# Two-layer decoder with cross-attention, recurrent mixing, linear attention and expert layers

A Trainium2 kernel in raw Bass, and a series of changes to it. Each change is traced through the code, then its result is given.

The kernel writes one instruction program per engine and orders the programs only by named semaphores, raised with `then_inc` and awaited with `wait_ge`. Tokens are handled in two halves; generators such as `small_stages(h)` and `linear_stages(h)` yield between steps, so that they can be interleaved with the attention loops `local` and `full`. Eight PSUM banks are shared out by hand: `X, Y, Z` are banks 5, 6 and 7, `full` uses banks 0, 1 and 7 for scores, 2 and 3 for transposed probabilities and 4 for outputs. The vector and scalar engines empty the banks into SBUF buffers, several of which share columns, such as `oT = q1T`. `keep_warm(n)` issues n filler matmuls into `bank[2][:, 0:256]` when the Python flag `alone[0]` is True while the program is built.

## The inputs

The reference program's inputs, by name, type and shape:

~~~text
x: float32 [16, 32, 128]
ctx_1024: float32 [16, 512, 128]
mask_Bx1xSxS2_fk0: float32 [16, 1, 32, 512]
L0_xattn_Wq: float32 [128, 128]
L0_xattn_bq: float32 [128]
L0_xattn_Wk: float32 [128, 128]
L0_xattn_bk: float32 [128]
L0_xattn_Wv: float32 [128, 128]
L0_xattn_bv: float32 [128]
L0_xattn_Wo: float32 [128, 128]
L0_xattn_bo: float32 [128]
L0_attn_w: float32 [128]
L0_attn_u: float32 [128]
L0_attn_mix_k: float32 [128]
L0_attn_mix_v: float32 [128]
L0_attn_mix_r: float32 [128]
L0_attn_Wk: float32 [128, 128]
L0_attn_Wv: float32 [128, 128]
L0_attn_Wr: float32 [128, 128]
L0_attn_Wo: float32 [128, 128]
L0_ffn_routing_W: float32 [8, 128]
L0_ffn_expert_bias: float32 [8]
L0_ffn_sW1: float32 [128, 64]
L0_ffn_sb1: float32 [64]
L0_ffn_sW2: float32 [64, 128]
L0_ffn_sb2: float32 [128]
L0_ffn_rW1: float32 [8, 128, 64]
L0_ffn_rb1: float32 [8, 64]
L0_ffn_rW2: float32 [8, 64, 128]
L0_ffn_rb2: float32 [8, 128]
L1_xattn_Wq: float32 [128, 128]
L1_xattn_bq: float32 [128]
L1_xattn_Wk: float32 [128, 128]
L1_xattn_bk: float32 [128]
L1_xattn_Wv: float32 [128, 128]
L1_xattn_bv: float32 [128]
L1_xattn_Wo: float32 [128, 128]
L1_xattn_bo: float32 [128]
L1_attn_gamma1: float32 [128]
L1_attn_beta1: float32 [128]
L1_attn_wq: float32 [128, 16, 8]
L1_attn_wk: float32 [128, 16, 8]
L1_attn_wv: float32 [128, 16, 8]
L1_attn_wo: float32 [16, 8, 128]
L1_attn_w1: float32 [128, 512]
L1_attn_b1: float32 [512]
L1_attn_w2: float32 [512, 128]
L1_attn_b2: float32 [128]
L1_ffn_Wg: float32 [128, 16]
L1_ffn_bg: float32 [16]
L1_ffn_W1: float32 [16, 128, 512]
L1_ffn_b1: float32 [16, 512]
L1_ffn_W2: float32 [16, 512, 128]
L1_ffn_b2: float32 [16, 128]
~~~

## The kernel

This version passes the check below. Parts that the changes do not touch are left out, as marked.

~~~python
from contextlib import ExitStack
import numpy as np
import concourse.bass as bass
from concourse import mybir
F32 = mybir.dt.float32
ALU = mybir.AluOpType
ACT = mybir.ActivationFunctionType
AX_X = mybir.AxisListType.X
P = 128
BATCH, SEQ, D = 16, 32, 128
TOK = BATCH * SEQ
TT = TOK // P
KEYS = 512
CTX = BATCH * KEYS
HEADS, HD = 16, 8
GROUPS = 4
LOCAL = KEYS // SEQ
KT = KEYS // P
HB, HT, HTOK = BATCH // 2, TT // 2, TOK // 2
UNITS = HB * GROUPS
E0, H0 = 8, 64
E1, H1 = 16, 512
CAP = TOK // E1
SLOTS = E1 * CAP
FF = 512
QSCALE = float(1.0 / np.sqrt(np.float32(HD)))
MASK_BIG = 1e15
NEG_STATE = -1e30
STAB = 0.001
EPS_OUTER, EPS_INNER = 1e-5, 1e-6
EARLY = [("ident", 128), ("bq0", 1), ("bk0", 1), ("bv0", 1), ("wq0", 128), ("wk0", 128), ("wk1", 128), ("bk1", 1),
         ("headsum", 64), ("own8", 8), ("wv0", 512), ("wo0", 128), ("bo0", 128)]
LATE = [("rk", 128), ("rv", 128), ("rr", 128), ("ro", 128), ("w", 1), ("u", 1), ("mk", 1), ("mv", 1), ("mr", 1),
        ("route", E0), ("eb", E0), ("sw1", H0), ("sb1", 1), ("rw1", 512), ("rb1", 4), ("rw2", 512), ("sw2", 128),
        ("rb2", 128), ("sb2", 128), ("spread", 512), ("before", E0 * E0),
        ("wq1", 128), ("wv1", 128), ("wo1", 128), ("bq1", 1), ("bv1", 1), ("bo1", 128),
        ("own4", 4), ("rows32", 32), ("heads32", 32),
# ... lines 38 to 40 left out
def width(pack):
    return sum(n for _, n in pack)
# ... lines 43 to 48 left out
PAIRS = 2 * UNITS // 2
LATE_OUT = 3
ROUNDS = PAIRS + LATE_OUT + 1
LINEAR = 2 * (2 * (HB - 1) + LATE_OUT + 3)
class Shifted:
    def __init__(self, tiles):
        self.tiles = tiles
    def __getitem__(self, at):
        return self.tiles[at[1]]
# ... lines 58 to 63 left out
    def join(self):
        self.eng.wait_ge(self.sem, self.n)
    def link(self, ins):
        self.add(ins)
        self.join()
def program(nc, x_d, early_d, late_d, ctx_d, ctok_d, mask_d, w1_d, w2_d, moeb_d, out_d):
    with ExitStack() as stack:
        def sb(name, cols, rows=P):
            return stack.enter_context(nc.sbuf_tensor(name + "_sb", [rows, cols], F32))
        sems = {}
        def sig(name):
            if name not in sems:
                sems[name] = stack.enter_context(nc.semaphore(name))
            return sems[name]
        bank = [stack.enter_context(nc.psum_tensor(f"bank{i}", [P, 512], F32)) for i in range(8)]
        early, late = sb("early", width(EARLY)), sb("late", width(LATE))
        ce, cl = columns(EARLY), columns(LATE)
        def wt(name, rows=P):
            if name in ce:
                return early[0:rows, ce[name][0]:ce[name][1]]
            return late[0:rows, cl[name][0]:cl[name][1]]
# ... lines 85 to 87 left out
        mask = sb("mask", CTX)
        x_tok = sb("x_tok", TOK)
        xb_tok = sb("xb_tok", TOK)
        xn_tok = sb("xn_tok", TOK)
        lnT = sb("lnT", TOK)
# ... lines 93 to 96 left out
        stats, aggr = sb("stats", TT * 6), sb("aggr", TT * 2)
        veps, rstd, minus_half, half = sb("veps", 2 * TT), sb("rstd", 2 * TT), sb("minus_half", 2 * TT), sb("half", TT * E0)
        small = sb("small", 1024)
        def tile(i, n=1, of=work):
            return of[:, 512 * i:512 * (i + n)]
        def tok3(a):
            return a.rearrange("p (t d) -> p t d", t=TT)
        x3, xb3, xn3 = tok3(x_tok[:, :]), tok3(xb_tok[:, :]), tok3(xn_tok[:, :])
        st3, ag3 = stats[:, :].rearrange("p (t k) -> p t k", t=TT), aggr[:, :].rearrange("p (t k) -> p t k", t=TT)
        def over_tiles(row):
            return row.unsqueeze(1).broadcast_to([P, TT, D])
        def cols(h):
            return slice(HTOK * h, HTOK * (h + 1))
        def tiles_of(h):
            return range(HT * h, HT * (h + 1))
# ... lines 112 to 117 left out
        X, Y, Z = bank[5], bank[6], bank[7]
# ... lines 119 to 124 left out
        NE = 4
# ... lines 126 to 129 left out
        TILE_Q = SEQ // KT
# ... lines 131 to 143 left out
        MH = CTX // 2
# ... lines 145 to 149 left out
        hid, at = part(mask, [HTOK] * 5, MH + MH // 2)
        (cfT, fc0, fc1), at = part(mask, [HTOK, HT * E0 * E0, HT * E0 * E0], at)
        cfT = cfT[0:E0, :]
        fr = [small[:, 100 + HT * E0 * i:100 + HT * E0 * (i + 1)] for i in range(10)]
        qc = [work[:, P * b:P * (b + 1)] for b in range(BATCH)]
        QC_HEAD = 2
        SB = (0, 1, 7)
        NS, NT, NSC, NPT = len(SB), 2, 4, 8
        q1T = tile(15)
        sc = [tile(4 + i) for i in range(NSC - 1)] + [spare[:, :]]
        pt = [tile(7 + i) for i in range(NPT)]
        rsum, rinv, smin = small[:, 640:704], small[:, 704:768], small[:, 768:832]
        oT = q1T
        vkey = v1[:, :].rearrange("p (b k f) -> p b k f", b=BATCH, k=KT)
        (qp, att, qk, rden, kp_tok, add1, res4, g2), at = part(mask, [HTOK] * 8, 0)
# ... lines 165 to 174 left out
        HS = SLOTS // 2
        YB = (6, 4, 7, 3)
        OB = (0, 1, 2, 5)
        RE = HT * E1
# ... lines 179 to 181 left out
        PIECES = (0, 2, 4, 8, 12, BATCH)
        PRE = 2
        MIDDLE = HB - PRE
        PROJ = [(kind, b) for h in range(2) for kind in "kv" for b in range(HB * h, HB * (h + 1))]
        LAST = PRE + 2 * MIDDLE + HB + 1
# ... lines 187 to 191 left out
        BY_DVE = (1, 4, 7)
# ... lines 193 to 215 left out
        STAGES = 15
        def finish(stages):
            for _ in stages:
                pass
# ... lines 220 to 261 left out
        def _(pool):
            g = nc.gpsimd
            pool.memset(q1T, 0.0).then_inc(sig("blank_ready"), 1)
            pool.memset(minus_half[:, :], -0.5).then_inc(sig("half_ready"), 1)
            pool.memset(half[:, :], 0.5).then_inc(sig("half_ready"), 1)
            pool.wait_ge(sig("half_ready"), 2)
            norms = [0]
            def inverse_std(tiles, extra=False):
                norms[0] += 1
                pool.wait_ge(sig("ln_var"), norms[0])
# ... lines 272 to 283 left out
            def queries(h):
# ... lines 285 to 288 left out
                for lo, hi in ((0, QC_HEAD), (QC_HEAD, HB)):
                    n, at = hi - lo, HB * h + lo
                    qv = q1T[:, SEQ * at:SEQ * (at + n)].rearrange("p (b q) -> p b q", b=n)
                    own = wt("own4").unsqueeze(1).unsqueeze(3).broadcast_to([P, n, 4, SEQ])
                    out = work[:, P * at:P * (at + n)].rearrange("p (b j q) -> p b j q", b=n, j=4)
                    g.tensor_tensor(out, qv.unsqueeze(2).broadcast_to([P, n, 4, SEQ]), own, ALU.mult)\
                        .then_inc(sig("qc_ready"), 1)
            def full(second, first):
                for w in range(PAIRS + 1):
                    if w % (PAIRS // 2) == 0 and w < PAIRS:
                        queries(2 * w // PAIRS)
                    beside(2 * w, second, first)
                    beside(2 * w + 1, second, first)
            def small_stages(h):
# ... lines 303 to 329 left out
                pool.wait_ge(sig("softplus_ready"), h + 1)
                g.tensor_tensor(fr[6], fr[5], half[:, 0:HT * E0], ALU.pow).then_inc(sig("act_ready"), 1)
                yield
                yield
# ... lines 334 to 342 left out
            def linear_stages(h):
                yield
                yield
                yield
                inverse_std(tiles_of(h), extra=True)
                yield
                for _ in range(6):
                    yield
                inverse_std(tiles_of(h))
                g.tensor_tensor(res4, x_tok[:, cols(h)], add1, ALU.add).then_inc(sig("res_ready"), 1)
                yield
                for _ in range(3):
                    yield
                inverse_std(tiles_of(h))
                yield
# ... lines 358 to 366 left out
        def _(act):
# ... lines 368 to 374 left out
            def projection():
                i = nproj[0]
                nproj[0] += 1
                if taker(i)[0] != "proj_out":
                    return
                kind, b = PROJ[i]
                act.wait_ge(sig("proj_done"), i + 1)
                src = bank[3 + i % 2][:, :]
                dst = (k1 if kind == "k" else v1)[:, KEYS * b:KEYS * (b + 1)]
                if kind == "k":
                    s.activation(dst, src, ACT.Identity, bias=wt("bk1")).then_inc(sig("proj_out"), 1)
                else:
                    s.copy(dst, src).then_inc(sig("proj_out"), 1)
# ... lines 388 to 469 left out
            def full(second, first):
                for w in range(PAIRS + 1):
                    for i in range(2):
                        u = 2 * w + i
                        if w < PAIRS:
                            act.wait_ge(sig("s1_min"), u + 1)
                            s.activation(sc[u % NSC], sc[u % NSC], ACT.Exp, bias=smin[:, u:u + 1], scale=-1.0,
                                         accum_out=rsum[:, u:u + 1]).then_inc(sig("p1_ready"), 1)
                        j = u - 2
                        if j >= 0 and copied(j)[0] == "pT_act":
                            act.wait_ge(sig("pT_ps"), j + 1)
                            if j >= NPT:
                                act.wait_ge(sig("o1_ready"), (j - NPT) // GROUPS + 1)
                            s.copy(pt[j % NPT], bank[2 + j % NT][:, :]).then_inc(sig("pT_act"), 1)
                        beside(u, second, first)
            def linear_stages(h):
# ... lines 486 to 492 left out
                act.wait_ge(sig("vtok_ps"), h + 1)
                if not h:
                    act.wait_ge(sig("vb_ready"), 1)
                for b in range(4):
                    at = 512 + P * b
                    s.activation(vb[:, at:at + P], vtok(h, 1), ACT.Identity, scale=wt("batchof")[:, b:b + 1])\
                        .then_inc(sig("vb2_ready"), 1)
                yield
                yield
# ... lines 502 to 527 left out
            act.wait_ge(sig("blank_ready"), 1)
            s.activation(wexp, q1T[:, 0:1], ACT.Exp).then_inc(sig("table_in"), 1)
            act.wait_ge(sig("early_in"), 16)
            act.wait_ge(sig("table_in"), 1)
# ... lines 532 to 548 left out
        def _(dve):
# ... lines 550 to 552 left out
            def statistics(src3, tiles, eps, extra=None):
                for t in tiles:
                    ch.add(v.bn_stats(st3[:, t, :], src3[:, t, :]))
                ch.join()
                for t in tiles:
                    ch.add(v.bn_aggr(ag3[:, t, :], st3[:, t, :]))
                ch.join()
                ts = slice(tiles.start, tiles.stop)
                if extra is None:
                    v.tensor_scalar(veps[:, ts], ag3[:, ts, 1], eps, None, ALU.add).then_inc(sig("ln_var"), 1)
                else:
                    second = slice(TT + tiles.start, TT + tiles.stop)
                    ch.link(v.tensor_scalar(veps[:, ts], ag3[:, ts, 1], eps, None, ALU.add))
                    ch.link(v.reciprocal(veps[:, second], veps[:, ts]))
                    ch.link(v.tensor_tensor(veps[:, second], veps[:, second], ag3[:, ts, 1], ALU.mult))
                    v.tensor_scalar(veps[:, second], veps[:, second], extra, None, ALU.add).then_inc(sig("ln_var"), 1)
                norms[0] += 1
            def normalize(src3, tiles, dst3=None):
                if dst3 is None:
                    dst3 = xn3
                    dve.wait_ge(sig("ln_rstd"), norms[0])
                    for t in tiles:
                        v.tensor_scalar(dst3[:, t, :], src3[:, t, :], ag3[:, t, 0:1], rstd[:, t:t + 1],
                                        ALU.subtract, ALU.mult).then_inc(sig("xn_ready"), 1)
                    ready[0] += len(tiles)
                else:
                    dve.wait_ge(sig("ln_rstd"), norms[0])
                    first, second = (rstd[:, k + tiles.start:k + tiles.stop] for k in (0, TT))
                    ch.link(v.tensor_tensor(second, second, first, ALU.mult))
                    for t in tiles:
                        v.tensor_scalar(xn3[:, t, :], src3[:, t, :], ag3[:, t, 0:1], rstd[:, TT + t:TT + t + 1],
                                        ALU.subtract, ALU.mult).then_inc(sig("xn_ready"), 1)
                    ready[0] += len(tiles)
                    for t in tiles:
                        ch.add(v.tensor_scalar(dst3[:, t, :], src3[:, t, :], ag3[:, t, 0:1], rstd[:, t:t + 1],
                                               ALU.subtract, ALU.mult))
                    ch.join()
            def residual(src, base, c):
                v.tensor_tensor(x_tok[:, c], src, base, ALU.add).then_inc(sig("x_new"), 1)
                xver[0] += 1
                dve.wait_ge(sig("x_new"), xver[0])
# ... lines 594 to 627 left out
                if h:
                    for i in range(LAST, len(PROJ)):
                        if taker(i)[0] == "proj_out_dve":
                            kind, b = PROJ[i]
                            dve.wait_ge(sig("proj_done"), i + 1)
                            src, k = bank[3 + i % 2][:, :], slice(KEYS * b, KEYS * (b + 1))
                            if kind == "k":
                                v.tensor_scalar(k1[:, k], src, wt("bk1"), None, ALU.add).then_inc(sig("proj_out_dve"), 1)
                            else:
                                v.tensor_copy(v1[:, k], src).then_inc(sig("proj_out_dve"), 1)
                        advance(stages, pace(step))
                        step += 1
            def small_stages(h):
                tiles, c = tiles_of(h), cols(h)
                yield
                dve.wait_ge(sig("xo_ps"), 3 * h + 1)
                dve.wait_ge(sig("xb_ready"), (1, 3)[h])
                residual(Y[:, 0:HTOK], xb_tok[:, c], c)
                statistics(x3, tiles, EPS_OUTER)
                yield
                normalize(x3, tiles)
                yield
                dve.wait_ge(sig("late_in"), 16)
                dve.wait_ge(sig("edges_ready"), 6 * h + 6)
                if h == 0:
                    dve.wait_ge(sig("wexp_raw"), 1)
                    ch.link(v.tensor_scalar(wexp, wexp, -1.0, None, ALU.mult))
                ch.link(v.memset(now(dec33), 0.0))
                ch.link(v.tensor_scalar(now(dec33), now(dec33), wexp, None, ALU.add))
                yield
                dve.wait_ge(sig("lnT_ready"), (2, 5)[h])
                ch.link(v.tensor_tensor(bs(dx), now(ln33), prev(ln33), ALU.subtract))
                for dst, mix in ((xk, "mk"), (xv, "mv"), (xr, "mr")):
                    v.scalar_tensor_tensor(bs(dst), bs(dx), wt(mix), prev(ln33), ALU.mult, ALU.add).then_inc(sig("mix_ready"), 1)
                yield
# ... lines 663 to 680 left out
                dve.wait_ge(sig("ab_exp"), h + 1)
                ch.add(v.tensor_tensor(bs(den), bs(ab[:, 0:HTOK]), prev(q33), ALU.mult))
                ch.link(v.tensor_tensor_scan(p33, A33, Bv33, 0.0, ALU.mult, ALU.add))
                yield
                ch.add(v.tensor_tensor(den, den, ab[:, HTOK:2 * HTOK], ALU.add))
                ch.link(v.tensor_tensor(bs(num), bs(ab[:, 0:HTOK]), prev(p33), ALU.mult))
                dve.wait_ge(sig("er_ready"), h + 1)
                dve.wait_ge(sig("bonus_ready"), h + 1)
                ch.add(v.scalar_tensor_tensor(den, er, 1.0, den, ALU.add, ALU.mult))
                ch.link(v.tensor_tensor(num, num, t_bv, ALU.add))
                yield
                ch.link(v.reciprocal(den, den))
                v.tensor_tensor(num, num, den, ALU.mult).then_inc(sig("rw_ready"), 1)
                yield
                yield
                yield
                dve.wait_ge(sig("xo_ps"), 3 * h + 2)
                residual(Y[:, 0:HTOK], x_tok[:, c], c)
                statistics(x3, tiles, EPS_OUTER)
                yield
                normalize(x3, tiles)
                yield
                yield
                e3 = lambda a: a.rearrange("p (t e) -> p t e", e=E0)
                logit, mag, ex, wl, lw, sp, av, t0, t1, cf = fr
                dve.wait_ge(sig("route_ps"), h + 1)
                eb = wt("eb").unsqueeze(1).broadcast_to([P, HT, E0])
                ch.link(v.tensor_tensor(e3(logit), e3(Y[:, 0:HT * E0]), eb, ALU.add))
                v.scalar_tensor_tensor(mag, logit, -1.0, logit, ALU.mult, ALU.max).then_inc(sig("abs_ready"), 1)
                dve.wait_ge(sig("e_ready"), h + 1)
                v.tensor_scalar(wl, ex, 1.0, None, ALU.add).then_inc(sig("w_ready"), 1)
                dve.wait_ge(sig("w_ready"), h + 1)
                ch.link(v.tensor_scalar(t0, wl, -1.0, 1e-30, ALU.add, ALU.max))
                ch.link(v.reciprocal(t0, t0))
                ch.add(v.scalar_tensor_tensor(t1, wl, 1.0, ex, ALU.is_equal, ALU.mult))
                ch.link(v.tensor_tensor(t0, t0, ex, ALU.mult))
                yield
                dve.wait_ge(sig("ln_ready"), h + 1)
                ch.link(v.tensor_tensor(t0, t0, lw, ALU.mult))
                ch.link(v.tensor_tensor(t0, t0, t1, ALU.add))
                v.scalar_tensor_tensor(sp, logit, 0.0, t0, ALU.max, ALU.add).then_inc(sig("softplus_ready"), 1)
                yield
                dve.wait_ge(sig("act_ready"), h + 1)
                pair = [P, HT, E0, E0]
                f4 = [a.rearrange("p (t e j) -> p t e j", t=HT, e=E0) for a in (fc0, fc1)]
                a_j, a_e = e3(av).unsqueeze(2).broadcast_to(pair), e3(av).unsqueeze(3).broadcast_to(pair)
                ch.add(v.tensor_tensor(f4[0], a_j, a_e, ALU.is_gt))
                ch.link(v.tensor_tensor(f4[1], a_j, a_e, ALU.is_equal))
                before = wt("before").unsqueeze(1).broadcast_to([P, HT, E0 * E0])
                f3 = fc1.rearrange("p (t k) -> p t k", t=HT)
                yield
                ch.link(v.tensor_tensor(f3, f3, before, ALU.mult))
                ch.link(v.tensor_tensor(fc0, fc0, fc1, ALU.add))
                ch.link(v.tensor_reduce(t1, fc0.rearrange("p (k j) -> p k j", j=E0), AX_X, ALU.add))
                v.scalar_tensor_tensor(cf, t1, 1.5, av, ALU.is_lt, ALU.mult).then_inc(sig("cf_ready"), 1)
                yield
                dve.wait_ge(sig("cfT_ps"), h + 1)
                v.tensor_copy(cfT, Y[0:E0, 0:HTOK]).then_inc(sig("cfT_ready"), 1)
                yield
                for n in range(4):
                    dve.wait_ge(sig("spread_ps"), 2 * h + n // 2 + 1)
                    dve.wait_ge(sig("hid_ready"), 5 * h + n + 1)
                    v.tensor_tensor(hid[n], hid[n], (X, Y)[n // 2][:, HTOK * (n % 2):HTOK * (n % 2 + 1)],
                                    ALU.mult).then_inc(sig("hsc_ready"), 1)
                yield
                yield
                dve.wait_ge(sig("xo_ps"), 3 * h + 3)
                dve.wait_ge(sig("xb_ready"), (2, 4)[h])
                residual(Y[:, 0:HTOK], xb_tok[:, c], c)
                statistics(x3, tiles, EPS_OUTER)
                yield
                normalize(x3, tiles)
                yield
                yield
                dve.wait_ge(sig("q1_ps"), h + 1)
                ch.link(v.tensor_scalar(q1T[:, c], Y[:, 0:HTOK], wt("bq1"), -QSCALE, ALU.add, ALU.mult))
                v.tensor_scalar(q1T[:, c], q1T[:, c], 1.0 / MASK_BIG, None, ALU.mult).then_inc(sig("q1_ready"), 1)
                yield
            def take_heads(n):
                dve.wait_ge(sig("o1_ready"), 4 * n + 4)
                o = bank[4][:, :].rearrange("p (b j q) -> p b j q", b=4, j=4)
                t = otmp[:, :].rearrange("p (b j q) -> p b j q", b=4, j=4)
                own_b = wt("own4").unsqueeze(1).unsqueeze(3).broadcast_to([P, 4, 4, SEQ])
                v.tensor_tensor(t, o, own_b, ALU.mult).then_inc(sig("o1_taken"), 1)
                dve.wait_ge(sig("o1_taken"), n + 1)
                ch.link(v.tensor_reduce(oT[:, P * n:P * (n + 1)].rearrange("p (b q) -> p b q", b=4),
                                        t.rearrange("p b j q -> p b q j"), AX_X, ALU.add))
            def full(second, first):
                for w in range(ROUNDS):
                    if w >= 8 + LATE_OUT and (w - 8 - LATE_OUT) % 8 == 0:
                        take_heads((w - 8 - LATE_OUT) // 8)
                    for i in range(2):
                        u = 2 * w + i
                        if w < PAIRS:
                            dve.wait_ge(sig("s1_ready"), u + 1)
                            if u >= NSC:
                                dve.wait_ge(sig("pT_ps"), u - NSC + 1)
                            b = u // GROUPS
                            if u in (0, UNITS, UNITS + UNITS // 2):
                                dve.wait_ge(sig(f"mask_in{u * 2 // UNITS - u // UNITS}"), 64)
                            v.tensor_tensor_reduce(sc[u % NSC], bank[SB[u % NS]][:, :], mask[:, KEYS * b:KEYS * (b + 1)], MASK_BIG,
                                                   3e38, ALU.add, ALU.min, smin[:, u:u + 1]).then_inc(sig("s1_min"), 1)
                    for i in range(2):
                        u = 2 * w + i
                        j = u - 2
                        if 0 <= j < 2 * PAIRS and copied(j)[0] == "pT_dve":
                            dve.wait_ge(sig("pT_ps"), j + 1)
                            if j >= NPT:
                                dve.wait_ge(sig("o1_ready"), (j - NPT) // GROUPS + 1)
                            v.tensor_copy(pt[j % NPT], bank[2 + j % NT][:, :]).then_inc(sig("pT_dve"), 1)
                        if w <= PAIRS:
                            beside(u, second, first)
            def linear_stages(h):
# ... lines 794 to 812 left out
                dve.wait_ge(sig("xb_ready"), 5)
                residual(Y[:, 0:HTOK], xb_tok[:, c], c)
                statistics(x3, tiles, EPS_OUTER, EPS_INNER)
                yield
# ... lines 817 to 843 left out
                dve.wait_ge(sig("ao_ps"), h + 1)
                v.tensor_tensor(add1, over(h)[:, 0:HTOK], xb_tok[:, c], ALU.add).then_inc(sig("add1_ready"), 1)
                dve.wait_ge(sig("add1_ready"), h + 1)
                a3 = add1.rearrange("p (t d) -> p t d", d=D)
# ... lines 848 to 859 left out
                dve.wait_ge(sig("res_ready"), h + 1)
                residual(g2, res4, c)
                yield
                statistics(x3, tiles, EPS_OUTER)
# ... lines 864 to 933 left out
        def _(pe):
            mm = nc.tensor.matmul
            ready, turned = [0], [0]
            def turn_norm(dst, tiles, *waits):
                for name, n in waits:
                    pe.wait_ge(sig(name), n)
                for i, t in enumerate(tiles):
                    ready[0] += 1
                    pe.wait_ge(sig("xn_ready"), ready[0])
                    last = nc.tensor.transpose(dst[:, P * i:P * (i + 1)], xn3[:, t, :], wt("ident"))
                last.then_inc(sig("lnT_ps"), 1)
                turned[0] += 1
            def wait_norm():
                pe.wait_ge(sig("lnT_ready"), turned[0])
            def project_tokens(dst, srcT, w, tiles=HT):
                for t in range(tiles):
                    last = mm(dst[:, P * t:P * (t + 1)], srcT[:, P * t:P * (t + 1)], w, start=True, stop=True)
                return last
# ... lines 952 to 971 left out
            def local(h, stages, pace):
# ... lines 973 to 982 left out
                def probabilities():
                    pe.wait_ge(sig("p0_ready"), h + 1)
                    for k in range(KT):
                        last = nc.tensor.transpose(bank[2][:, P * k:P * (k + 1)], e0[:, P * k:P * (k + 1)], wt("ident"))
                    last.then_inc(sig("p0T_ps"), 1)
                def mixed(c):
# ... lines 989 to 1000 left out
                def values():
                    pe.wait_ge(sig("z_out"), HB * (h + 1))
                    for j in range(4):
                        for n in range(4):
                            head = 4 * n + j
                            last = mm(bank[2][32 * n:32 * n + 32, 0:HTOK], wt("wv0")[:, 32 * head:32 * head + 32], zh[:, head, :],
                                      start=(j == 0), stop=(j == 3), skip_group_check=True)
                    last.then_inc(sig("o0_ps"), 1)
# ... lines 1009 to 1027 left out
                step += 1
                for c in range(HB * h, HB * (h + 1)):
                    mixed(c)
                    if c % HB >= NE - 1:
                        advance(stages, pace(step))
                        step += 1
                projection()
                values()
                if h:
                    while nproj[0] < len(PROJ):
                        projection()
                        advance(stages, pace(step))
                        step += 1
            def small_stages(h):
                tiles, c = tiles_of(h), cols(h)
                pe.wait_ge(sig("o0_ready"), h + 1)
                project_tokens(Y, o0T[:, c], wt("wo0")).then_inc(sig("xo_ps"), 1)
                keep_warm(5)
                yield
                yield
                yield
                turn_norm(X, tiles)
                yield
                yield
                for n, src in enumerate((xk, xv, xr)):
                    pe.wait_ge(sig("mix_ready"), 3 * h + n + 1)
                    if n == 0:
                        wait_norm()
                    dst = (X[:, 0:HTOK], X[:, HTOK:], Y[:, 0:HTOK])[n]
                    mm(dst, wt(("rk", "rv", "rr")[n]), src, start=True, stop=True).then_inc(sig("rkvr_ps"), 1)
                keep_warm(10)
                yield
                yield
                yield
                yield
                yield
                yield
                yield
                pe.wait_ge(sig("rw_ready"), h + 1)
                project_tokens(Y, num, wt("ro")).then_inc(sig("xo_ps"), 1)
                keep_warm(5)
                yield
                yield
                yield
                turn_norm(X, tiles, ("v_out", h + 1))
                yield
                wait_norm()
                for t in range(HT):
                    last = mm(Y[:, E0 * t:E0 * (t + 1)], lnT[:, c][:, P * t:P * (t + 1)], wt("route"), start=True, stop=True)
                last.then_inc(sig("route_ps"), 1)
                def hidden(a, at):
                    for n in range(2):
                        last = mm(a[:, HTOK * n:HTOK * (n + 1)], wt("rw1")[:, P * (at + n):P * (at + n + 1)], lnT[:, c],
                                  start=True, stop=True)
                    last.then_inc(sig("hid_ps"), 1)
                hidden(X, 0)
                yield
                pe.wait_ge(sig("abs_ready"), h + 1)
                hidden(Y, 2)
                keep_warm(2)
                yield
                pe.wait_ge(sig("hid_ready"), 5 * h + 2)
                mm(X[0:H0, 0:HTOK], wt("sw1"), lnT[:, c], start=True, stop=True).then_inc(sig("hid_ps"), 1)
                yield
                yield
                pe.wait_ge(sig("cf_ready"), h + 1)
                pe.wait_ge(sig("hid_ready"), 5 * h + 5)
                cf3 = fr[9].rearrange("p (t e) -> p t e", e=E0)
                for t in range(HT):
                    last = nc.tensor.transpose(Y[0:E0, P * t:P * (t + 1)], cf3[:, t, :], wt("ident"))
                last.then_inc(sig("cfT_ps"), 1)
                keep_warm(1)
                yield
                pe.wait_ge(sig("cfT_ready"), h + 1)
                for n in range(4):
                    last = mm((X, Y)[n // 2][:, HTOK * (n % 2):HTOK * (n % 2 + 1)], wt("spread", E0)[:, P * n:P * (n + 1)], cfT,
                              start=True, stop=True)
                    if n % 2:
                        last.then_inc(sig("spread_ps"), 1)
                yield
                pe.wait_ge(sig("hsc_ready"), 4 * h + 4)
                for t in range(HT):
                    k = slice(P * t, P * (t + 1))
                    mm(Y[:, k], cfT[:, k], wt("rb2", E0), start=True, stop=False)
                    mm(Y[:, k], hid[4][0:H0, k], wt("sw2", H0), start=False, stop=False)
                    for n in range(4):
                        last = mm(Y[:, k], hid[n][:, k], wt("rw2")[:, P * n:P * (n + 1)], start=False, stop=(n == 3))
                last.then_inc(sig("xo_ps"), 1)
                keep_warm(5)
                yield
                yield
                yield
                turn_norm(X, tiles)
                yield
                wait_norm()
                mm(Y[:, 0:HTOK], wt("wq1"), lnT[:, c], start=True, stop=True).then_inc(sig("q1_ps"), 1)
                keep_warm(4)
                yield
            def scores(w):
                b = w // 2
                if w == 0:
                    pe.wait_ge(sig("z_out"), BATCH)
                    for i in (len(PROJ) - 2, len(PROJ) - 1):
                        name, n = taker(i)
                        pe.wait_ge(sig(name), n)
                else:
                    pe.wait_ge(sig("s1_min"), 2 * w - 1)
                if b % HB in (0, QC_HEAD) and w % 2 == 0:
                    pe.wait_ge(sig("qc_ready"), 2 * (b // HB) + (1 if b % HB < QC_HEAD else 2))
                for i in range(2):
                    u = 2 * w + i
                    g = u % GROUPS
                    r = slice(32 * g, 32 * g + 32)
                    mm(bank[SB[u % NS]][:, :], qc[b][r, :], k1[r, KEYS * b:KEYS * (b + 1)], start=True, stop=True)\
                        .then_inc(sig("s1_ready"), 1)
            def turn(u):
# ... lines 1144 to 1147 left out
                for k in range(KT):
                    last = nc.tensor.transpose(bank[2 + u % NT][:, P * k:P * (k + 1)], sc[u % NSC][:, P * k:P * (k + 1)], wt("ident"))
                last.then_inc(sig("pT_ps"), 1)
            def outputs(b, part):
# ... lines 1152 to 1165 left out
            def full(second, first):
                for w in range(ROUNDS):
                    if w < PAIRS:
                        scores(w)
                    if 1 <= w <= PAIRS:
                        turn(2 * (w - 1))
                    if LATE_OUT <= w < PAIRS + LATE_OUT:
                        outputs((w - LATE_OUT) // 2, (w - LATE_OUT) % 2)
                    if w <= PAIRS:
                        beside(2 * w, second, first)
                        if w:
                            turn(2 * w - 1)
                        beside(2 * w + 1, second, first)
            def linear_stages(h):
# ... lines 1180 to 1187 left out
                yield
                keep_warm(2)
                pe.wait_ge(sig("o1T_ready"), h + 1)
                project_tokens(Y, oT[:, c], wt("wo1")).then_inc(sig("xo_ps"), 1)
                keep_warm(8)
                yield
                yield
                turn_norm(X, tiles)
                keep_warm(2)
                yield
                wait_norm()
                mm(X[:, 0:HTOK], wt("lq"), lnT[:, c], start=True, stop=True)
                project_tokens(X[:, HTOK:], lnT[:, c], wt("lk")).then_inc(sig("qk_ps"), 1)
                for t in range(HT):
                    last = mm(vtok(h, t), lnT[:, c][:, P * t:P * (t + 1)], wt("lv"), start=True, stop=True)
                last.then_inc(sig("vtok_ps"), 1)
                keep_warm(3)
                yield
                pe.wait_ge(sig("kp_ready"), h + 1)
                pe.wait_ge(sig("vb_ready"), h + 1)
                if not h:
                    pe.wait_ge(sig("vb2_ready"), 4)
                for t in range(HT):
                    last = mm(Y[:, 4 * t:4 * t + 4], kp_tok[:, P * t:P * (t + 1)], wt("batchof"), start=True, stop=True)
                last.then_inc(sig("ksum_ps"), 1)
                for t in range(HT):
                    if t:
                        pe.wait_ge(sig("vb2_ready"), 4 * (h + 1))
                        if not h:
                            pe.wait_ge(sig("qksum_ready"), 1)
                    mm((X, over(h))[t][:, :], kp_tok[:, P * t:P * (t + 1)], vb[:, 512 * t:512 * (t + 1)],
                       start=True, stop=True).then_inc(sig("kvs_ps"), 1)
                yield
                yield
                pe.wait_ge(sig("qksum_ready"), h + 1)
                if not h:
                    pe.wait_ge(sig("kvs_ready"), HT)
                mm(Y[:, 0:HTOK], wt("samehead"), qk, start=True, stop=True).then_inc(sig("den_ps"), 1)
                pe.wait_ge(sig("kvs_ready"), HT * (h + 1))
# ... lines 1227 to 1229 left out
                last.then_inc(sig("num_ps"), 1)
                keep_warm(2)
                yield
                pe.wait_ge(sig("att_ready"), h + 1)
                project_tokens(over(h), att, wt("lo")).then_inc(sig("ao_ps"), 1)
                keep_warm(5)
                yield
                yield
                turn_norm(X, tiles)
                keep_warm(2)
                yield
                wait_norm()
# ... lines 1242 to 1246 left out
                yield
                keep_warm(2)
                pe.wait_ge(sig("ffh_ready"), 4 * h + 4)
                for t in range(HT):
# ... lines 1251 to 1254 left out
                if h:
                    for j in range(2):
                        dispatch(0, j)
                keep_warm(4)
                yield
                yield
                yield
                turn_norm(X, tiles)
                keep_warm(1)
                yield
                wait_norm()
                for t in tiles:
                    last = mm(Y[:, E1 * t:E1 * (t + 1)], lnT[:, P * t:P * (t + 1)], wt("wg"), start=True, stop=True)
                last.then_inc(sig("gate_ps"), 1)
                keep_warm(7)
                yield
                yield
                yield
                pe.wait_ge(sig("onehot_ready"), h + 1)
                dst = bank[0][:, RE * h:RE * (h + 1)]
                mm(dst, wt("upto"), mr[5][:, RE * h:RE * (h + 1)], start=True, stop=False)
                for back in range(1, HT * (h + 1)):
                    lo = max(RE * h, E1 * back)
                    last = mm(bank[0][:, lo:RE * (h + 1)], wt("ones"), mr[5][:, lo - E1 * back:RE * (h + 1) - E1 * back],
                              start=False, stop=(back == HT * (h + 1) - 1))
                last.then_inc(sig("count_ps"), 1)
                if h:
                    keep_warm(2)
                yield
                yield
            def dispatch(h, j):
                for t in tiles_of(h):
                    pe.wait_ge(sig("disp_ready"), t + 1)
                    last = mm(bank[(4, 3)[j]][:, 0:HS], xn3[:, t, :], disp[t][:, HS * j:HS * (j + 1)],
                              start=(t == 0), stop=(t == TT - 1), skip_group_check=True)
                return last
            def keep_warm(n):
                for _ in range(n if alone[0] else 0):
                    mm(bank[2][:, 0:256], wt("ident"), wt("wv0")[:, 0:256], start=True, stop=True)
            alone = [True]
            pe.wait_ge(sig("blank_ready"), 1)
            for _ in range(7):
                mm(bank[2][:, 0:256], q1T[:, 0:P], q1T[:, 0:256], start=True, stop=True)
            pe.wait_ge(sig("early_in"), 16)
            alone[0] = False
            projection()
            turn_norm(X, range(TT))
            for _ in range(1, PRE):
                projection()
            wait_norm()
            mm(Y[:, :], wt("wq0"), lnT[:, :], start=True, stop=True).then_inc(sig("q0_ps"), 1)
            local(0, iter(()), pace_local)
            stages = small_stages(0)
            local(1, stages, pace_local)
            alone[0] = True
            finish(stages)
            alone[0] = False
            first = linear_stages(0)
            full(small_stages(1), first)
            alone[0] = True
            last_stages(first, linear_stages(1))
            for j in range(2):
                dispatch(1, j).then_inc(sig("buf_ps"), 1)
            pe.wait_ge(sig("w1_in"), 16)
            for g in range(4):
                if g % 2 == 0:
                    pe.wait_ge(sig(("buf_a_ready", "buf_b_ready")[g // 2]), 1)
                for j in range(4):
                    e = 4 * g + j
                    last = mm(bank[g][32 * j:32 * j + 32, :], bufT[:, CAP * e:CAP * (e + 1)], w1e[:, e, :], start=True, stop=True,
                              skip_group_check=True)
                last.then_inc(sig("hm_ps"), 1)
            pe.wait_ge(sig("slotbc_ready"), 1)
            for t in range(TT):
                last = nc.tensor.transpose(X[:, P * t:P * (t + 1)], tok3(slotbc)[:, t, :], wt("ident"))
            last.then_inc(sig("slotT_ps"), 1)
            for g in range(4):
                pe.wait_ge(sig("hm_ready"), g + 1)
                for k in range(4):
                    last = nc.tensor.transpose(bank[g][:, P * k:P * (k + 1)], hmoe[:, 512 * g + P * k:512 * g + P * (k + 1)], wt("ident"))
                last.then_inc(sig("hmT_ps"), 1)
            pe.wait_ge(sig("w2_in"), 16)
# ... lines 1337 to 1352 left out
def constants():
# ... lines 1354 to 1356 left out
    out = {
        "ident": r == f,
        "headsum": np.concatenate([(np.arange(32) // 16 == h) & (np.arange(32) % 16 == r // HD) for h in range(2)], 1),
        "spread": np.concatenate([r == 2 * n + f // H0 for n in range(4)], 1),
        "before": np.broadcast_to(np.tril(np.ones((E0, E0)), -1).reshape(1, -1), (P, E0 * E0)),
        "own8": r // LOCAL == np.arange(8)[None, :],
        "own4": r // HD % 4 == np.arange(4)[None, :],
# ... lines 1364 to 1374 left out
def kernel(**inputs):
# ... lines 1376 to 1391 left out
    parts.update(
        wq0=a["L0_xattn_Wq"].T, wk0=a["L0_xattn_Wk"].T, wv0=by_head(a["L0_xattn_Wv"].T), wo0=a["L0_xattn_Wo"].T,
        bq0=col("L0_xattn_bq"), bk0=col("L0_xattn_bk"), bv0=col("L0_xattn_bv"), bo0=rows("L0_xattn_bo"),
        rk=a["L0_attn_Wk"].T, rv=a["L0_attn_Wv"].T, rr=a["L0_attn_Wr"].T, ro=a["L0_attn_Wo"].T,
        w=col("L0_attn_w"), u=col("L0_attn_u"), mk=col("L0_attn_mix_k"), mv=col("L0_attn_mix_v"), mr=col("L0_attn_mix_r"),
        route=a["L0_ffn_routing_W"].T, eb=rows("L0_ffn_expert_bias"), sw1=a["L0_ffn_sW1"], sb1=col("L0_ffn_sb1"),
        rw1=a["L0_ffn_rW1"].transpose(1, 0, 2).reshape(P, -1), rb1=a["L0_ffn_rb1"].reshape(4, P).T,
        rw2=tiles(a["L0_ffn_rW2"].reshape(E0 * H0, D)), sw2=a["L0_ffn_sW2"], rb2=a["L0_ffn_rb2"], sb2=rows("L0_ffn_sb2"),
        wq1=a["L1_xattn_Wq"], wk1=a["L1_xattn_Wk"], wv1=a["L1_xattn_Wv"], wo1=a["L1_xattn_Wo"],
        bq1=col("L1_xattn_bq"), bk1=col("L1_xattn_bk"), bv1=col("L1_xattn_bv"), bo1=rows("L1_xattn_bo"),
# ... lines 1402 to 1425 left out
    arrays = {k: np.ascontiguousarray(v) for k, v in arrays.items()}
    nc = bacc.Bacc("TRN2", target_bir_lowering=False, num_devices=1)
    args = [nc.dram_tensor(k, v.shape, F32, kind="ExternalInput").ap() for k, v in arrays.items()]
    args.append(nc.dram_tensor("out", (TOK, D), F32, kind="ExternalOutput").ap())
# ... lines 1430 to 1433 left out
~~~

## The check

Each version is built for the chip and then run in the instruction-level simulator with its race detector on. The run must end, and the outputs must be finite and agree with the reference within bounds. A version can fail by a data race (a PSUM bank conflict among them), a semaphore race, a deadlock, NaN or inf, wrong values, a read of memory that it has not written, or a refusal by the build. The simulator fills memory that was never written with NaN and refuses most reads of bytes that still belong to an earlier tile.

## Change 1, to the kernel above

This one passes the check and is taken as given; a later change starts from it.

~~~diff
--- before.py
+++ after.py
@@ -1290,11 +1290,10 @@
                 return last
             def keep_warm(n):
                 for _ in range(n if alone[0] else 0):
-                    mm(bank[2][:, 0:256], wt("ident"), wt("wv0")[:, 0:256], start=True, stop=True)
+                    mm(bank[2][:, 0:256], q1T[:, 0:P], q1T[:, 0:256], start=True, stop=True)
             alone = [True]
             pe.wait_ge(sig("blank_ready"), 1)
-            for _ in range(7):
-                mm(bank[2][:, 0:256], q1T[:, 0:P], q1T[:, 0:256], start=True, stop=True)
+            keep_warm(7)
             pe.wait_ge(sig("early_in"), 16)
             alone[0] = False
             projection()
@@ -1306,9 +1305,7 @@
             local(0, iter(()), pace_local)
             stages = small_stages(0)
             local(1, stages, pace_local)
-            alone[0] = True
             finish(stages)
-            alone[0] = False
             first = linear_stages(0)
             full(small_stages(1), first)
             alone[0] = True
~~~

## Change 2, on top of change 1

This one passes the check and is taken as given; a later change starts from it.

~~~diff
--- before.py
+++ after.py
@@ -1042,7 +1042,6 @@
                 tiles, c = tiles_of(h), cols(h)
                 pe.wait_ge(sig("o0_ready"), h + 1)
                 project_tokens(Y, o0T[:, c], wt("wo0")).then_inc(sig("xo_ps"), 1)
-                keep_warm(5)
                 yield
                 yield
                 yield
@@ -1055,7 +1054,6 @@
                         wait_norm()
                     dst = (X[:, 0:HTOK], X[:, HTOK:], Y[:, 0:HTOK])[n]
                     mm(dst, wt(("rk", "rv", "rr")[n]), src, start=True, stop=True).then_inc(sig("rkvr_ps"), 1)
-                keep_warm(10)
                 yield
                 yield
                 yield
@@ -1065,7 +1063,6 @@
                 yield
                 pe.wait_ge(sig("rw_ready"), h + 1)
                 project_tokens(Y, num, wt("ro")).then_inc(sig("xo_ps"), 1)
-                keep_warm(5)
                 yield
                 yield
                 yield
@@ -1113,7 +1110,6 @@
                     for n in range(4):
                         last = mm(Y[:, k], hid[n][:, k], wt("rw2")[:, P * n:P * (n + 1)], start=False, stop=(n == 3))
                 last.then_inc(sig("xo_ps"), 1)
-                keep_warm(5)
                 yield
                 yield
                 yield
@@ -1121,7 +1117,6 @@
                 yield
                 wait_norm()
                 mm(Y[:, 0:HTOK], wt("wq1"), lnT[:, c], start=True, stop=True).then_inc(sig("q1_ps"), 1)
-                keep_warm(4)
                 yield
             def scores(w):
                 b = w // 2
~~~

## Change 3, on top of change 2

~~~diff
--- before.py
+++ after.py
@@ -1081,7 +1081,6 @@
                 yield
                 pe.wait_ge(sig("abs_ready"), h + 1)
                 hidden(Y, 2)
-                keep_warm(2)
                 yield
                 pe.wait_ge(sig("hid_ready"), 5 * h + 2)
                 mm(X[0:H0, 0:HTOK], wt("sw1"), lnT[:, c], start=True, stop=True).then_inc(sig("hid_ps"), 1)
@@ -1093,7 +1092,6 @@
                 for t in range(HT):
                     last = nc.tensor.transpose(Y[0:E0, P * t:P * (t + 1)], cf3[:, t, :], wt("ident"))
                 last.then_inc(sig("cfT_ps"), 1)
-                keep_warm(1)
                 yield
                 pe.wait_ge(sig("cfT_ready"), h + 1)
                 for n in range(4):
@@ -1200,8 +1198,6 @@
                 yield
                 pe.wait_ge(sig("kp_ready"), h + 1)
                 pe.wait_ge(sig("vb_ready"), h + 1)
-                if not h:
-                    pe.wait_ge(sig("vb2_ready"), 4)
                 for t in range(HT):
                     last = mm(Y[:, 4 * t:4 * t + 4], kp_tok[:, P * t:P * (t + 1)], wt("batchof"), start=True, stop=True)
                 last.then_inc(sig("ksum_ps"), 1)
~~~

The change deletes two `keep_warm` calls from `small_stages` and, in `linear_stages`, the wait on `vb2_ready` that preceded the `ksum_ps` matmuls in the first half. Two things are to be checked: whether the scalar engine's reads of `vtok(0, 1)` are ordered before the matmuls that write `Y` and `X`, and whether `vb[:, 512:]` is complete before the second `kvs_ps` matmul reads it.

`linear_stages(0)` is handed to `full`, which holds banks 0, 1 and 7 for scores, 2 and 3 for transposes and 4 for outputs. `lq` and `lk` fill all 512 columns of `X`, bank 5. That leaves `Y`, bank 6, for `vtok(0, 1)`. The scalar engine reads it in four activations, each raising `vb2_ready`, and before the first it executes `act.wait_ge(sig("vb_ready"), 1)`. The tensor engine now waits for `kp_ready` and for that same `vb_ready` at 1, then writes `Y[:, 4 * t:4 * t + 4]`. `vb_ready` comes before all four reads, and the count that follows them is not awaited here. The Trainium skill's page "PSUM — Partial Sum Buffer" forbids a TensorE write and a ScalarE read in one bank and quadrant at once, whatever the columns. This is a data race, and a chip could collide too.

The second `kvs_ps` matmul keeps `pe.wait_ge(sig("vb2_ready"), 4 * (h + 1))`, which is 4, so `vb[:, 512:]` is complete. That wait stands behind the `ksum_ps` matmuls and cannot protect them.

Verdict: it fails with a data race.

Result: the version failed with a data race.

~~~text
PsumBankConflict: PSUM bank conflict (core 0): PE WRITE(bank6) and the earlier Activation READ(bank6) both use PSUM bank 6, partitions 0-31, and nothing orders them: the earlier instruction is Activation instruction #165 and engine PE is only synchronized with Activation instructions through #159. Two engines may not access one 2048-byte PSUM bank within the same 32-partition quadrant at the same time, reads included and whether or not their bytes overlap (here partitions 0-127 on Activation and 0-127 on PE): the bank is one single-ported RAM per partition and the hardware does not arbitrate. On trn2 the NEFF runs to completion and NRT reports TRAINIUM_NC_ERROR_TYPE_PSUM_COLLISION (NRT_EXEC_COMPLETED_WITH_ERR, code 1004), a colliding read can return corrupted data and a colliding Activation or DVE write is mostly dropped; measured for every pairing of a PE write, an Activation read or write and a DVE read or write in one block, clean across quadrants and across banks. Order the two with a semaphore wait, or put them on different banks. (neuron-cc's scheduler fences such pairs, in a pass concourse does not run; Tile serializes the accesses to each PSUM bank.)
[cut]
~~~

## Change 4, to the kernel above

~~~diff
--- before.py
+++ after.py
@@ -1042,7 +1042,6 @@
                 tiles, c = tiles_of(h), cols(h)
                 pe.wait_ge(sig("o0_ready"), h + 1)
                 project_tokens(Y, o0T[:, c], wt("wo0")).then_inc(sig("xo_ps"), 1)
-                keep_warm(5)
                 yield
                 yield
                 yield
@@ -1065,7 +1064,6 @@
                 yield
                 pe.wait_ge(sig("rw_ready"), h + 1)
                 project_tokens(Y, num, wt("ro")).then_inc(sig("xo_ps"), 1)
-                keep_warm(5)
                 yield
                 yield
                 yield
@@ -1084,7 +1082,6 @@
                 yield
                 pe.wait_ge(sig("abs_ready"), h + 1)
                 hidden(Y, 2)
-                keep_warm(2)
                 yield
                 pe.wait_ge(sig("hid_ready"), 5 * h + 2)
                 mm(X[0:H0, 0:HTOK], wt("sw1"), lnT[:, c], start=True, stop=True).then_inc(sig("hid_ps"), 1)
@@ -1113,7 +1110,6 @@
                     for n in range(4):
                         last = mm(Y[:, k], hid[n][:, k], wt("rw2")[:, P * n:P * (n + 1)], start=False, stop=(n == 3))
                 last.then_inc(sig("xo_ps"), 1)
-                keep_warm(5)
                 yield
                 yield
                 yield
@@ -1121,7 +1117,6 @@
                 yield
                 wait_norm()
                 mm(Y[:, 0:HTOK], wt("wq1"), lnT[:, c], start=True, stop=True).then_inc(sig("q1_ps"), 1)
-                keep_warm(4)
                 yield
             def scores(w):
                 b = w // 2
@@ -1306,9 +1301,7 @@
             local(0, iter(()), pace_local)
             stages = small_stages(0)
             local(1, stages, pace_local)
-            alone[0] = True
             finish(stages)
-            alone[0] = False
             first = linear_stages(0)
             full(small_stages(1), first)
             alone[0] = True
~~~

The change deletes five of the `keep_warm` calls in the tensor engine's `small_stages`, and no longer sets `alone[0]` to True around `finish(stages)`. Two things are to be checked: whether `bank[2]` passes from the `o0_ps` reader to the first `turn` under waits that remain, and whether `alone[0]` has the intended value at the remaining `keep_warm(10)` and `keep_warm(1)` and later in `last_stages`.

`values()` writes columns 0 to 255 of `bank[2]` and raises `o0_ps`; `small_stages` opens by waiting for `o0_ready` at h + 1 before `project_tokens` uses `o0T`. The body of `keep_warm` is one `mm` into `bank[2][:, 0:256]`, with no `wait_ge` and no `then_inc`. Deleting calls removes writes of that bank and not one wait or increment: `mix_ready`, `rw_ready`, `abs_ready`, `cf_ready`, `hsc_ready` and the `xn_ready` counts still precede `turn(0)`, and `scores(1)` still waits for `s1_min` at 1. `turn(0)` writes four blocks of 128 columns, all 512 of the bank, and raises `pT_ps`. The copies wait for `pT_ps` at j + 1, so they read transposes and no filler product.

`alone[0]` turns False after `early_in` and stays so through `local(1, stages, pace_local)`, `finish(stages)` and `full`. `keep_warm(10)` and `keep_warm(1)` loop zero times. `alone[0] = True` still stands between `full` and `last_stages`, whose calls issue with `ident` and `wv0`, both in the `early` buffer awaited through `early_in`.

Verdict: it passes the check.

Result: the version passed the check.

## Change 5, to the kernel above

~~~diff
--- before.py
+++ after.py
@@ -1306,9 +1306,7 @@
             local(0, iter(()), pace_local)
             stages = small_stages(0)
             local(1, stages, pace_local)
-            alone[0] = True
             finish(stages)
-            alone[0] = False
             first = linear_stages(0)
             full(small_stages(1), first)
             alone[0] = True
~~~

The change removes the two assignments to `alone[0]` around `finish(stages)`, so the `keep_warm` calls reached there issue no matmuls. Two things are to be checked: whether every hand-over of `bank[2]`, `X` and `Y` in `small_stages(0)` rests on semaphore waits rather than on those matmuls, and whether `alone[0]` still becomes True before `last_stages` runs.

A `keep_warm` matmul writes `bank[2][:, 0:256]` and carries neither `wait_ge` nor `then_inc`, so no count in the program includes one. For h = 0, from `hidden(Y, 2)` on, the banks change hands by these lines; the waits before it are as they were. `hidden(Y, 2)` waits for `abs_ready` at 1, raised after the linked add has read the logits from `Y`. `sw1` into `X` waits for `hid_ready` at 2. The transposes into `Y` wait for `cf_ready` at 1 and `hid_ready` at 5. The spread matmuls wait for `cfT_ready`, raised by the copy out of `Y`. The final sums in `Y` wait for `hsc_ready` at 4, raised by the four products that read `X` and `Y`. The `wq1` matmul follows `xn_ready`, which comes after the residual's read of `Y`. In `bank[2]`, `turn(0)` overwrites 4 × 128 = 512 columns, and its readers wait for `pT_ps`.

`keep_warm` reads the flag when it is called. `alone[0] = True` remains directly after `full(small_stages(1), first)` and before `last_stages(first, linear_stages(1))`, so the fillers there still issue.

Verdict: it passes the check.

Result: the version passed the check.
